# A change to a kernel

A Trainium2 kernel in Tile for eight cores. Each change is traced through the code before it is run; then its result is given, and at the end why.

## The kernel

This version passes the check below. Parts that the changes do not touch are left out, as marked.

~~~python
import concourse.bass as bass
import concourse.tile as tile
from concourse import mybir
BF = mybir.dt.bfloat16
F16 = mybir.dt.float16
F32 = mybir.dt.float32
U32 = mybir.dt.uint32
ALU = mybir.AluOpType
ACT = mybir.ActivationFunctionType
AX = mybir.AxisListType
ET = mybir.EngineType
RG = [list(range(8))]
CORES = ("core_a", "core_b", "hbm")
ROUNDS = 6
def input_shard_spec():
    return {
        "x": (None, CORES, None),
        "L0_ffn_up_w": (CORES, None, None),
        "L0_ffn_up_b": (CORES, None),
        "L0_ffn_gw": (CORES, None, None),
        "L0_ffn_gb": (CORES, None),
        "L0_ffn_down_w": (CORES, None, None),
        "L0_ffn_down_b": (CORES, None),
    }
def kernel(tc, ins, outs):
    nc = tc.nc
    hd = nc.dram_tensor("hd_rows", [4096, 256], F16)
    dd = [nc.dram_tensor(f"dd_rows{e}", [4096, 256], BF) for e in range(2)]
    with tc.sbuf_pool(name="cst", bufs=1) as P, tc.sbuf_pool(name="wk", bufs=2) as W, \
            tc.psum_pool(name="ps", bufs=1) as PS:
        with tc.manual_schedule(engines={ET.PE, ET.Activation, ET.DVE, ET.Pool, ET.SP}):
            body(tc, nc, ins, outs[0], hd, dd, P, W, PS)
def body(tc, nc, ins, out, hd, dd, P, W, PS):
    V, A, G, T, S = nc.vector, nc.scalar, nc.gpsimd, nc.tensor, nc.sync
    BUFS = {"r": 2, "z": 2, "hn": 2, "m": 1, "wt": 1}
    def ps(tag, shape, dt=F32):
        return PS.tile(shape, dt, tag=tag, name=f"ps_{tag}", bufs=BUFS[tag])
    def after(d, target, why):
        tc.add_manual_dep(d.ins, target.ins.name, mybir.DependencyInfo(
            mybir.DependencyClass.Sync, mybir.DependencyReason.DATA), reason=why)
    def rowsplit(ap):
        return ap.rearrange("(c p) f -> p c f", p=128)
    ctx_sb = P.tile([128, 2, 256], BF, name="ctx_sb")
    S.dma_start(out=ctx_sb[:], in_=ins["ctx_1024"][:, :, :].rearrange("(i j) m f -> (j m) i f", i=2))
    x_sb = P.tile([128, 4, 256], BF, name="x_sb")
    for i in range(2):
        S.dma_start(out=x_sb[:, 2 * i:2 * i + 2, :], in_=ins["x"][2 * i:2 * i + 2, :, :].rearrange("b p f -> p b f"))
    wk_sb = P.tile([128, 2, 256], BF, name="wk_sb")
    A.dma_start(out=wk_sb[:], in_=rowsplit(ins["L0_xattn_Wk"][:, :]))
    wq_sb = P.tile([128, 2, 256], BF, name="wq_sb")
    A.dma_start(out=wq_sb[:], in_=rowsplit(ins["L0_xattn_Wq"][:, :]))
    wih_sb = P.tile([128, 6, 256], BF, name="wih_sb")
    whh_sb = P.tile([128, 6, 256], BF, name="whh_sb")
    wv_sb = P.tile([128, 2, 256], BF, name="wv_sb")
    rows = P.tile([16, 128], BF, name="rows")
    S.dma_start(out=rows[0:2, :], in_=ins["L0_xattn_slot_norm_w"][:].rearrange("(c p) -> c p", p=128))
    S.dma_start(out=rows[2:4, :], in_=ins["L0_xattn_input_norm_w"][:].rearrange("(c p) -> c p", p=128))
    S.dma_start(out=rows[4:10, :], in_=ins["L0_xattn_gru_bih"][:].rearrange("(c p) -> c p", p=128))
    S.dma_start(out=rows[10:16, :], in_=ins["L0_xattn_gru_bhh"][:].rearrange("(c p) -> c p", p=128))
    S.dma_start(out=wv_sb[:], in_=rowsplit(ins["L0_xattn_Wv"][:, :]))
    S.dma_start(out=wih_sb[:], in_=rowsplit(ins["L0_xattn_gru_wih"][:, :]))
    S.dma_start(out=whh_sb[:], in_=rowsplit(ins["L0_xattn_gru_whh"][:, :]))
    bhn_row = P.tile([1, 256], BF, name="bhn_row")
    S.dma_start(out=bhn_row[:], in_=ins["L0_xattn_gru_bhh"][512:768].rearrange("(o f) -> o f", o=1))
    g_row = P.tile([1, 2], BF, name="g_row")
    S.dma_start(out=g_row[0:1, 0:1], in_=ins["g_xattn"][:].rearrange("(o f) -> o f", o=1))
    S.dma_start(out=g_row[0:1, 1:2], in_=ins["g_ffn"][:].rearrange("(o f) -> o f", o=1))
    gate_sb = P.tile([16, 256], BF, name="gate_sb")
    S.dma_start(out=gate_sb[:], in_=ins["L0_ffn_gate_w"][:, :])
    shg_sb = P.tile([128, 4, 256], BF, name="shg_sb")
    shu_sb = P.tile([128, 4, 256], BF, name="shu_sb")
    shd_sb = P.tile([128, 2, 512], BF, name="shd_sb")
    S.dma_start(out=shg_sb[:], in_=rowsplit(ins["L0_ffn_sh_gate_w"][:, :]))
    S.dma_start(out=shu_sb[:], in_=rowsplit(ins["L0_ffn_sh_up_w"][:, :]))
    rows2 = P.tile([32, 128], BF, name="rows2")
    db_row = P.tile([1, 2, 256], BF, name="db_row")
    raww = P.tile([128, 2, 2, 8, 256], BF, name="raww", tag="big0")
    upw, gww = raww[:, 0], raww[:, 1]
    dww = P.tile([128, 2, 2, 1024], BF, name="dww", tag="big2")
    wbf = P.tile([128, 512], BF, name="wbf")
    V.memset(wbf[:], 0.0)
    ones32 = P.tile([128, 128], F32, name="ones32")
    G.memset(ones32[:], 1.0)
    id32 = P.tile([128, 128], F32, name="id32")
    G.affine_select(out=id32[:], in_=ones32[:], compare_op=ALU.is_equal, fill=0.0, base=0,
                    pattern=[[-1, 128]], channel_multiplier=1)
    mhalf = P.tile([128, 8], F32, name="mhalf")
    G.memset(mhalf[:], -0.5)
    tiny = P.tile([128, 2], F32, name="tiny")
    V.memset(tiny[:], 0.0)
    A.activation(tiny[:, 0:1], tiny[:, 1:2], ACT.Tanh)
    onesc = P.tile([128, 1], F16, name="onesc")
    V.memset(onesc[:], 1.0)
    onesbf = P.tile([128, 128], BF, name="onesbf")
    V.memset(onesbf[:], 1.0)
    idbf = P.tile([128, 128], BF, name="idbf")
    V.tensor_copy(idbf[:], id32[:])
    id16 = P.tile([128, 128], F16, name="id16")
    V.tensor_copy(id16[:], id32[:])
    idh16 = P.tile([128, 128], F16, name="idh16")
    V.tensor_scalar(idh16[:], id32[:], 0.5, None, op0=ALU.mult)
    ones1 = P.tile([1, 512], BF, name="ones1")
    V.memset(ones1[:], 1.0)
    def keep_warm(n, tag="wt"):
        p = ps(tag, [128, 512])
        for _ in range(n):
            T.matmul(p[:], lhsT=wbf[:, 0:128], rhs=wbf[:], start=True, stop=True)
    keep_warm(7)
    xT = P.tile([128, 2, 512], BF, name="xT")
    pxT = ps("wt", [128, 8, 128], BF)
    for b in range(4):
        for c in range(2):
            T.transpose(pxT[:, 4 * c + b, :], x_sb[:, b, 128 * c:128 * (c + 1)], idbf[:])
    pr = ps("m", [128, 16], BF)
    T.transpose(pr[:], rows[:], idbf[0:16, 0:16])
    cols = P.tile([128, 16], F32, name="cols")
    A.copy(cols[:], pr[:])
    wslot16 = P.tile([128, 2], F32, name="wslot16")
    A.activation(wslot16[:], cols[:, 0:2], ACT.Copy, scale=0.0625)
    junk = P.tile([128, 256], BF, name="junk")
    cs = P.tile([128, 2], F32, name="cs")
    for i in range(2):
        V.scalar_tensor_tensor(junk[:], ctx_sb[:, i, :], 1.0, ctx_sb[:, i, :], op0=ALU.mult, op1=ALU.mult, accum_out=cs[:, i:i + 1])
    vc = P.tile([128, 2], F32, name="vc")
    V.tensor_scalar(vc[:], cs[:], 1.0 / 256, 1e-6, op0=ALU.mult, op1=ALU.add)
    cr = P.tile([128, 2], F32, name="cr")
    G.tensor_tensor(cr[:], vc[:], mhalf[:, 0:2], op=ALU.pow)
    st6 = P.tile([128, 4, 6], F32, name="st6")
    mv = P.tile([128, 4, 2], F32, name="mv")
# ... lines 130 to 133 left out
    vx5t = P.tile([128, 4], F32, name="vx5")
    vx5 = vx5t[:]
    V.tensor_scalar(vx5, mv[:, :, 1], 1e-5, None, op0=ALU.add)
    rstdt = P.tile([128, 4], F32, name="rstd")
    rstd = rstdt[:]
    G.tensor_tensor(rstd, vx5, mhalf[:, 0:4], op=ALU.pow)
    wihT = P.tile([128, 2, 768], BF, name="wihT")
    whhT = P.tile([128, 2, 768], BF, name="whhT")
    def gruT(src, c, tag):
        p = ps(tag, [128, 6, 128], BF)
        for q in range(6):
            T.transpose(p[:, q, :], src[:, q, 128 * c:128 * (c + 1)], idbf[:])
        return p[:].rearrange("p q f -> p (q f)")
    pn = P.tile([128, 2, 256], F16, name="pn")
    for i in range(2):
        A.activation(pn[:, i, :], ctx_sb[:, i, :], ACT.Identity, scale=cr[:, i:i + 1])
    gq = P.tile([128, 2, 256], F16, name="gq")
    pgq = []
    for c in range(2):
# ... lines 153 to 155 left out
        pgq.append(p)
    pp = [ps("r", [128, 256], F16) for c in range(2)]
    for c in range(2):
        for i in range(2):
            T.transpose(pp[c][:, 128 * i:128 * (i + 1)], pn[:, i, 128 * c:128 * (c + 1)], id16[:])
    for c in range(2):
        A.copy(gq[:, c, :], pgq[c][:])
    pnT = P.tile([128, 2, 256], F16, name="pnT")
    for c in range(2):
        A.activation(pnT[:, c, :], pp[c][:], ACT.Identity, scale=cols[:, 2 + c:3 + c])
    V.tensor_copy(xT[:].rearrange("p c f -> p (c f)"), pxT[:].rearrange("p q f -> p (q f)"))
    pwv = ps("hn", [128, 2, 256], BF)
    for c in range(2):
        for q in range(2):
            T.transpose(pwv[:, c, 128 * q:128 * (q + 1)], wv_sb[:, q, 128 * c:128 * (c + 1)], idbf[:])
    at = P.tile([128, 2, 256], F16, name="at")
    for c in range(2):
        p = ps("z", [128, 256])
        for j in range(2):
            T.matmul(p[:], lhsT=gq[:, j, 128 * c:128 * (c + 1)], rhs=pnT[:, j, :], start=j == 0, stop=j == 1)
        A.activation(at[:, c, :], p[:], ACT.Identity, scale=wslot16[:, c:c + 1])
    wvT = P.tile([128, 2, 256], BF, name="wvT")
    A.copy(wvT[:].rearrange("p c f -> p (c f)"), pwv[:].rearrange("p c f -> p (c f)"))
    pwih = [gruT(wih_sb, 0, "hn"), None]
    nmr = P.tile([128, 4], F32, name="nmr")
    V.scalar_tensor_tensor(nmr[:], mv[:, :, 0], -1.0, rstd, op0=ALU.mult, op1=ALU.mult)
    s0 = P.tile([128, 4, 256], F16, name="s0")
    for b in range(3):
        V.tensor_scalar(s0[:, b, :], x_sb[:, b, :], mv[:, b, 0:1], rstd[:, b:b + 1], op0=ALU.subtract, op1=ALU.mult)
    A.activation(s0[:, 3, :], x_sb[:, 3, :], ACT.Identity, bias=nmr[:, 3:4], scale=rstd[:, 3:4])
    ms0 = P.tile([128, 4], F32, name="ms0")
    V.tensor_mul(ms0[:], rstd, rstd)
    V.tensor_mul(ms0[:], ms0[:], mv[:, :, 1])
    V.tensor_scalar(ms0[:], ms0[:], 1e-6, None, op0=ALU.add)
    rs = W.tile([128, 4], F32, name="rs")
    G.tensor_tensor(rs[:], ms0[:], mhalf[:, 0:4], op=ALU.pow)
    VT = P.tile([128, 2, 256], F16, name="VT")
    pvt = ps("z", [128, 2, 256])
    for c in range(2):
        for j in range(2):
            T.matmul(pvt[:, c, :], lhsT=wvT[:, j, 128 * c:128 * (c + 1)], rhs=pnT[:, j, :], start=j == 0, stop=j == 1)
    sl0 = P.tile([128, 2, 512], F16, name="sl0")
    p0 = [ps("r", [128, 2, 256], F16) for q in range(2)]
    for b in range(4):
        for c in range(2):
            T.transpose(p0[b // 2][:, c, 128 * (b % 2):128 * (b % 2 + 1)], s0[:, b, 128 * c:128 * (c + 1)], id16[:])
    A.copy(sl0[:, :, 0:256], p0[0][:])
    V.tensor_copy(wihT[:, 0, :], pwih[0])
    A.copy(sl0[:, :, 256:512], p0[1][:])
    V.tensor_copy(VT[:].rearrange("p c f -> p (c f)"), pvt[:].rearrange("p c f -> p (c f)"))
    sl = sl0
    brz = P.tile([128, 4], F32, name="brz")
    tg = P.tile([128, 2], F32, name="tg")
    blkc = P.tile([128, 2], F32, name="blkc")
    G.memset(blkc[:], 0.0)
    G.memset(blkc[0:64, 0:1], 1.0)
    G.memset(blkc[64:128, 1:2], 1.0)
    m80 = P.tile([128, 8], F32, name="m80")
    G.memset(m80[:], -80.0)
    ablk = P.tile([128, 2, 2, 128], F16, name="ablk")
    G.memset(ablk[:], 0.0)
    vp = P.tile([128, 2, 768], F16, name="vp")
    def zero_piece(k):
        e, i = k // 4, k % 4
        return S.dma_start(out=dd[e][1024 * i:1024 * (i + 1), :].rearrange("(p k a) f -> p k (a f)", p=128, k=4),
                           in_=wbf[:].unsqueeze(1).to_broadcast([128, 4, 512]))
    shgT = P.tile([128, 2, 512], BF, name="shgT")
    shuT = P.tile([128, 2, 512], BF, name="shuT")
    shdT = P.tile([128, 4, 256], BF, name="shdT")
    upT = P.tile([128, 2, 2, 1024], BF, name="upT")
    gwT = P.tile([128, 2, 2, 1024], BF, name="gwT")
    dwT = P.tile([128, 2, 8, 256], BF, name="dwT")
    def filler(name, tag="wt"):
        p = ps(tag, [128, 8, 128], BF)
        flat = p[:].rearrange("p q f -> p (q f)")
        if name in ("shg", "shu"):
            src, dst = (shg_sb, shgT) if name == "shg" else (shu_sb, shuT)
            for c in range(2):
                for q in range(4):
                    T.transpose(p[:, 4 * c + q, :], src[:, q, 128 * c:128 * (c + 1)], idbf[:])
            d = dst[:].rearrange("p c f -> p (c f)")
        elif name == "shd":
            for f in range(4):
                for q in range(2):
                    T.transpose(p[:, 2 * f + q, :], shd_sb[:, q, 128 * f:128 * (f + 1)], idbf[:])
            d = shdT[:].rearrange("p f d -> p (f d)")
        else:
# ... lines 243 to 254 left out
    def values(i):
        for n0, n1 in ((0, 512), (512, 768)):
            p = ps("r" if n0 == 0 else "z", [128, 512])
            for j in range(2):
                T.matmul(p[:, 0:n1 - n0], lhsT=VT[:, j, 128 * i:128 * (i + 1)], rhs=wihT[:, j, n0:n1], start=j == 0, stop=j == 1)
            (V.tensor_copy if i == 0 else A.copy)(vp[:, i, n0:n1], p[:, 0:n1 - n0])
    gw18 = P.tile([128, 2, 18], BF, name="gw18")
    gsq = P.tile([128, 2, 16], BF, name="gsq")
    ax = P.tile([128, 4, 18], F32, name="ax")
    wsum = P.tile([128, 16], F32, name="wsum")
    nrm = P.tile([128, 16], F32, name="nrm")
    lsend = P.tile([128, 8, 10], F32, name="lsend")
    def gate_weights():
        pgt = ps("wt", [128, 2, 16], BF)
        for c in range(2):
            T.transpose(pgt[:, c, :], gate_sb[:, 128 * c:128 * (c + 1)], idbf[0:16, 0:16])
        G.memset(gw18[:, :, 16:18], 1.0 / 256)
        V.tensor_copy(gw18[:, :, 0:16], pgt[:])
        V.scalar_tensor_tensor(gsq[:], gw18[:, :, 0:16], 1.01, gw18[:, :, 0:16], op0=ALU.mult, op1=ALU.mult)
    nsq = P.tile([128, 18], F32, name="nsq")
    def gate_sums():
        pq = ps("z", [128, 6, 18])
        for b in range(4):
            for c in range(2):
                T.matmul(pq[:, b, :], lhsT=xT[:, c, 128 * b:128 * (b + 1)], rhs=gw18[:, c, :], start=c == 0, stop=c == 1)
        for c in range(2):
            T.matmul(pq[:, 4, :], lhsT=onesbf[:], rhs=gw18[:, c, :], start=c == 0, stop=c == 1)
        for c in range(2):
            T.matmul(pq[:, 5, 0:16], lhsT=onesbf[:], rhs=gsq[:, c, :], start=c == 0, stop=c == 1)
        T.matmul(pq[:, 5, 16:18], lhsT=ones1[0:1, 0:128], rhs=g_row[:], start=True, stop=True)
        V.tensor_copy(ax[:], pq[:, 0:4, :])
        V.tensor_copy(wsum[:], pq[:, 4, 0:16])
        V.tensor_scalar(nsq[:], pq[:, 5, :], 1e-30, None, op0=ALU.add)
        A.activation(tg[:], nsq[:, 16:18], ACT.Tanh)
    def gate_norms():
        phalf = P.tile([128, 16], F32, name="phalf")
        G.memset(phalf[:], 0.5)
        G.tensor_tensor(nrm[:], nsq[:, 0:16], phalf[:], op=ALU.pow)
        G.tensor_copy(lsend[:, :, 8:10], nrm[:].rearrange("p (s e) -> p s e", e=2))
    FILL = {
        0: [None, None, None, None, "shg"],
        1: ["shu", "shd", ("u", 0, 0), ("u", 0, 1), ("g", 0, 0)],
        2: [("g", 0, 1), ("d", 0, 0), ("d", 0, 1), ("u", 1, 0), ("u", 1, 1)],
        3: [("g", 1, 0), ("g", 1, 1), ("d", 1, 0), ("d", 1, 1)],
    }
    def fill(it, k):
        if FILL[it][k] is None:
            return lambda: None
        return filler(FILL[it][k])
    sq = None
    rc = {}
    for it in range(3):
        pm = ps("m", [128, 512])
        psc = pm[:, 0:256].rearrange("p (b m) -> p b m", b=4)
        if it > 0:
# ... lines 310 to 313 left out
            ms = W.tile([128, 4], F32, name="ms")
            V.tensor_scalar(ms[:], pm[:, 256:260], 1.0 / 256, 1e-6, op0=ALU.mult, op1=ALU.add)
            rs = W.tile([128, 4], F32, name="rs")
            G.tensor_tensor(rs[:], ms[:], mhalf[:, 0:4], op=ALU.pow)
        for b in range(4):
            for c in range(2):
                T.matmul(psc[:, b, :], lhsT=sl[:, c, 128 * b:128 * (b + 1)], rhs=at[:, c, 64 * b:64 * (b + 1)], start=c == 0, stop=c == 1)
        def hid(tag, f0, c, bias):
            p = ps(tag, [128, 512])
            for j in range(2):
                T.matmul(p[:], lhsT=whhT[:, j, f0 + 128 * c:f0 + 128 * (c + 1)], rhs=sl[:, j, :], start=j == 0, stop=j == 1 and not bias)
            if bias:
                T.matmul(p[:], lhsT=bhn_row[0:1, 128 * c:128 * (c + 1)], rhs=ones1[:], start=False, stop=True)
            return p
        if it == 0:
            pwih[1] = gruT(wih_sb, 1, "hn")
            A.copy(wihT[:, 1, :], pwih[1])
            pwhh = [gruT(whh_sb, c, "hn" if c == 0 else "wt") for c in range(2)]
        else:
            if it == 1:
                gate_sums()
            else:
                routing_consts_a(rc, P, V, id32)
            gr = [hid("r", 0, c, False) for c in range(2)]
            e1 = fill(it, 1)
            e1()
        sc = W.tile([128, 4, 64], F32, name="sc")
        pt = []
        for i in range(2):
            V.tensor_mul(sc[:, 2 * i:2 * i + 2], psc[:, 2 * i:2 * i + 2], rs[:, 2 * i:2 * i + 2].unsqueeze(2).to_broadcast([128, 2, 64]))
        for i in range(2):
            p = ps("m" if i == 0 else "z", [128, 128])
            T.transpose(p[:], sc[:, 2 * i:2 * i + 2, :].rearrange("p b m -> p (b m)"), id32[:])
            pt.append(p)
        st = W.tile([128, 4], F32, name="st")
        ex = W.tile([128, 2, 128], F16, name="ex")
# ... lines 350 to 353 left out
        ev = W.tile([128, 8, 4], F32, name="ev")
        with tc.collective(replica_groups=RG, shared_outs=[ev[:]], sems=1) as cc:
            (sem,) = cc.sems
            inc = cc.remote_dma_broadcast_einops(ev[:], st[:], remote_sem=sem, repeat="R p f -> S p R f")
            cc.wait_inc(sem, inc, acquire=[ev[:]])
        e3 = lambda: None
        if it == 0:
            A.copy(whhT[:, 0, :], pwhh[0])
            V.tensor_copy(whhT[:, 1, :], pwhh[1])
            values(0)
            values(1)
# ... lines 365 to 369 left out
        else:
            if it == 1:
                routing_consts_pool(rc, P, G, ones32)
                gate_norms()
            else:
                routing_consts_b(rc, P, V, id32)
            e2_ = fill(it, 2)
            e2_()
            gn = [hid("hn", 512, c, True) for c in range(2)]
            e3 = fill(it, 3)
            gz = [hid("z", 256, c, False) for c in range(2)]
        dl = W.tile([128, 2, 8], F32, name="dl")
        for i in range(2):
            cmb = V.scalar_tensor_tensor(dl[:, i, :], ev[:, :, i], st[:, i:i + 1], m80[:], op0=ALU.subtract, op1=ALU.max)
        xe = W.tile([128, 2, 8], F32, name="xe")
        A.activation(xe[:], dl[:], ACT.Exp, scale=-1.0)
        e3()
        zs = W.tile([128, 2, 8], F32, name="zs")
        zt = W.tile([128, 2], F32, name="zt")
        for i in range(2):
            V.scalar_tensor_tensor(zs[:, i, :], xe[:, i, :], 1.0, ev[:, :, 2 + i], op0=ALU.mult, op1=ALU.mult, accum_out=zt[:, i:i + 1])
        zi = W.tile([128, 2], F32, name="zi")
        V.reciprocal(zi[:], zt[:])
        fc = W.tile([128, 2, 2], F16, name="fc")
        V.scalar_tensor_tensor(fc[:], zi[:].unsqueeze(2).to_broadcast([128, 2, 2]), 1024.0, blkc[:].unsqueeze(1).to_broadcast([128, 2, 2]), op0=ALU.mult, op1=ALU.mult)
        e2 = W.tile([128, 2, 128], F16, name="e2")
        for i in range(2):
            V.tensor_scalar(e2[:, i, :], ex[:, i, :], zi[:, i:i + 1], 1024.0, op0=ALU.mult, op1=ALU.mult)
        pu_ = ps("m", [128, 512])
        for i in range(2):
            T.matmul(pu_[:, 2 * i:2 * i + 2], lhsT=ex[:, i, :], rhs=fc[:, i, :], start=True, stop=True)
        if it == 0:
            gn.append(hid("hn", 512, 0, True))
        else:
            fill(it, 4)()
        ra = W.tile([128, 4], F32, name="ra")
        V.tensor_scalar(ra[:], pu_[:, 0:4], 1024e-6, None, op0=ALU.add)
        ri = W.tile([128, 4], F16, name="ri")
        with nc.allow_low_precision(reason="fp16 normaliser feeds an fp16 matmul"):
            V.reciprocal(ri[:], ra[:])
        rb = W.tile([128, 4, 64], F16, name="rb")
        V.tensor_copy(rb[:], ri[:].unsqueeze(2).to_broadcast([128, 4, 64]))
        pR = pu_[:, 256:512].rearrange("p (i t) -> p i t", i=2)
        for i in range(2):
            T.matmul(pR[:, i, :], lhsT=rb[:, 2 * i:2 * i + 2, :].rearrange("p j m -> p (j m)"), rhs=id16[:], start=True, stop=True)
        if it == 0:
            gn.append(hid("hn", 512, 1, True))
        for j in range(2):
            V.tensor_mul(ablk[64 * j:64 * (j + 1), :, j, :], e2[64 * j:64 * (j + 1)], pR[64 * j:64 * (j + 1)])
        def gx(p, f0, first):
            for i in range(2):
                T.matmul(p[:, 256 * i:256 * (i + 1)], lhsT=vp[:, i, f0:f0 + 128], rhs=ablk[:, i].rearrange("p j t -> p (j t)"),
                         start=first and i == 0, stop=True, skip_group_check=True)
# ... lines 423 to 443 left out
        def act(name, p, func, bias, scale):
            t = W.tile([128, 512], F16, name=name, bufs=1)
            A.activation(t[:], p[:], func, bias=bias, scale=scale)
            return t
        for c in range(2):
            gx(gr[c], 128 * c, False)
        if it == 0:
            gz = [hid("z", 256, c, False) for c in range(2)]
        for c in range(2):
            gx(gz[c], 256 + 128 * c, False)
        tr = [act(f"tr{c}", gr[c], ACT.Tanh, brz[:, c:c + 1], 0.5) for c in range(2)]
        px_, u = [], []
        for c in range(2):
# ... lines 457 to 459 left out
        for c in range(2):
            t = W.tile([128, 512], F16, name=f"u{c}", bufs=1)
# ... lines 462 to 464 left out
        for c in range(2):
            tz = act(f"tz{c}", gz[c], ACT.Tanh, brz[:, 2 + c:3 + c], 0.5)
            n_.append(act(f"n{c}", px_[c], ACT.Tanh, cols[:, 8 + c:9 + c], 1.0))
            wc = W.tile([128, 512], F16, name=f"wc{c}", bufs=1)
# ... lines 469 to 471 left out
        nsl = W.tile([128, 2, 512], F16, name="sl")
        sq = W.tile([128, 2, 512], F16, name="sq", bufs=1)
        if it == 2:
            xs = W.tile([128, 2, 512], F16, name="xs", bufs=1)
        for c in range(2):
            zc = W.tile([128, 512], F16, name=f"zc{c}", bufs=1)
# ... lines 478 to 485 left out
            else:
                V.tensor_mul(sq[:, 1, :], nsl[:, 1, :], nsl[:, 1, :])
                if it == 2:
                    V.tensor_mul(xs[:, 1, :], nsl[:, 1, :], sl0[:, 1, :])
        if it == 2:
            A.activation(tiny[:, 0:1], tiny[:, 1:2], ACT.Silu)
        if it == 0:
            fill(0, 4)()
        fill(it + 1, 0)()
        sl = nsl
        if it == 1:
            sg2 = P.tile([128, 4], F32, name="sg2")
# ... lines 498 to 507 left out
    pf = ps("hn", [128, 4, 256], F16)
# ... lines 509 to 513 left out
    q = P.tile([128, 4, 20], F32, name="q")
    V.tensor_copy(q[:, :, 16:20], pq[:, :, 16:20])
    v1 = P.tile([128, 4], F32, name="v1")
    V.tensor_mul(v1[:], q[:, :, 16], q[:, :, 16])
    v3 = P.tile([128, 4], F32, name="v3")
    V.scalar_tensor_tensor(v3[:], q[:, :, 19], 1.0 / 256, sg2[:], op0=ALU.mult, op1=ALU.mult)
    v2 = P.tile([128, 4], F32, name="v2")
    V.scalar_tensor_tensor(v2[:], q[:, :, 18], 1.0 / 256, v1[:], op0=ALU.mult, op1=ALU.subtract)
    v4 = P.tile([128, 4], F32, name="v4")
    V.scalar_tensor_tensor(v4[:], v2[:], tg[:, 0:1], v3[:], op0=ALU.mult, op1=ALU.add)
    v5 = P.tile([128, 4], F32, name="v5")
    V.scalar_tensor_tensor(v5[:], v4[:], tg[:, 0:1], vx5, op0=ALU.mult, op1=ALU.add)
    v6 = P.tile([128, 4], F32, name="v6")
    V.tensor_scalar(v6[:], v5[:], 1e-5, None, op0=ALU.max)
    r1 = P.tile([128, 4], F32, name="r1")
    G.tensor_tensor(r1[:], v6[:], mhalf[:, 0:4], op=ALU.pow)
    rl = P.tile([128, 4, 17], F32, name="rl")
    V.scalar_tensor_tensor(rl[:], pq[:, :, 0:17], tg[:, 0:1], ax[:, :, 0:17], op0=ALU.mult, op1=ALU.add)
    mw = P.tile([128, 4, 16], F32, name="mw")
    V.tensor_mul(mw[:], rl[:, :, 16:17].to_broadcast([128, 4, 16]), wsum[:].unsqueeze(1).to_broadcast([128, 4, 16]))
    V.tensor_sub(mw[:], rl[:, :, 0:16], mw[:])
    x1 = P.tile([128, 4, 256], F32, name="x1")
# ... lines 536 to 539 left out
    L = P.tile([128, 8, 10], F32, name="L")
# ... lines 541 to 544 left out
    nm1 = P.tile([128, 4], F32, name="nm1")
    V.scalar_tensor_tensor(nm1[:], rl[:, :, 16], -1.0, r1[:], op0=ALU.mult, op1=ALU.mult)
    h16 = P.tile([128, 4, 256], F16, name="h16")
# ... lines 548 to 552 left out
    for b in range(4):
        lx = W.tile([128, 8, 2, 8], F32, name="lx")
        V.tensor_copy(lx[:], L[:, :, 2 * b:2 * b + 2].unsqueeze(3).to_broadcast([128, 8, 2, 8]))
        T.transpose(plr[b // 2][:, b % 2, :], lx[:].rearrange("p r e j -> p (r e j)"), id32[:])
    lrt = P.tile([128, 512], F32, name="lrt")
# ... lines 558 to 566 left out
    nj = P.tile([128, 2], F32, name="nj")
    nP = P.tile([128, 1], F32, name="nP")
    V.scalar_tensor_tensor(nj[:], em32[:], 16.02, L[:, 0, 8:10], op0=ALU.mult, op1=ALU.mult, accum_out=nP[:])
    stp = P.tile([128, ROUNDS], F32, name="stp")
    V.tensor_scalar(stp[:], c17[:], nP[:, 0:1], None, op0=ALU.mult)
    nstp = P.tile([128, ROUNDS], F32, name="nstp")
    V.tensor_scalar(nstp[:], stp[:], -1.0, None, op0=ALU.mult)
    jD = P.tile([128, ROUNDS], F32, name="jD")
    V.tensor_scalar(jD[:], stp[:], jst0[:, 0:1], None, op0=ALU.mult)
    jA = P.tile([128, ROUNDS], F32, name="jA")
    V.scalar_tensor_tensor(jA[:], stp[:], -8.0, jD[:], op0=ALU.mult, op1=ALU.subtract)
    lo = P.tile([128, 1], F32, name="lo0")
    V.tensor_scalar(lo[:], nP[:], -1.0, None, op0=ALU.mult)
    nlo = nP
    tD = W.tile([128, 1], F32, name="tD")
    tA = W.tile([128, 1], F32, name="tA")
# ... lines 583 to 585 left out
    scr = P.tile([128, 512], F16, name="scr")
    scrA = P.tile([128, 512], BF, name="scrA")
    hT16 = P.tile([128, 2, 512], F16, name="hT16")
    acs = P.tile([128, 4, 512], BF, name="acs")
    x2 = P.tile([128, 4, 256], F32, name="x2")
    pend = []
    def hT_mm():
        pT = ps("hn", [128, 2, 512], F16)
        for c in range(2):
            for b in range(4):
                T.transpose(pT[:, c, 128 * b:128 * (b + 1)], h16[:, b, 128 * c:128 * (c + 1)], id16[:])
        def rest():
            A.copy(hT16[:].rearrange("p c f -> p (c f)"), pT[:].rearrange("p c f -> p (c f)"))
        return rest
    def shared_mm(f):
# ... lines 601 to 605 left out
        def rest():
            sg_ = W.tile([128, 512], F16, name="silu")
            A.activation(sg_[:], pgg[:], ACT.Silu)
            su_ = W.tile([128, 512], F16, name="shup")
            A.copy(su_[:], pu[:])
            G.tensor_mul(acs[:, f, :], su_[:], sg_[:])
        return rest
    pend.append(hT_mm())
    for r in range(ROUNDS):
        ca = W.tile([128, 1], F32, name="ca")
# ... lines 616 to 619 left out
        cd = W.tile([128, 1], F32, name="cd")
# ... lines 621 to 623 left out
        if r < ROUNDS - 1:
            lD = W.tile([128, 1], F32, name="lD")
            V.tensor_scalar(lD[:], jD[:, r + 1:r + 2], lo[:, 0:1], None, op0=ALU.add)
            lA = W.tile([128, 1], F32, name="lA")
            V.tensor_scalar(lA[:], lo[:], -1.0, jA[:, r + 1:r + 2], op0=ALU.mult, op1=ALU.add)
        c16 = W.tile([128, 16], F16, name="c16")
# ... lines 630 to 634 left out
        k16 = W.tile([128, 16], F32, name="k16")
        kk = W.tile([128, 1], F32, name="kk")
        V.tensor_scalar(k16[:], pc[:], 511.5, None, op0=ALU.is_ge, op1=ALU.add, accum_out=kk[:])
        if r < ROUNDS - 1:
            tA = W.tile([128, 1], F32, name="tA")
            V.scalar_tensor_tensor(tA[:], kk[:], nstp[:, r:r + 1], lA[:], op0=ALU.mult, op1=ALU.add)
            tD = W.tile([128, 1], F32, name="tD")
            V.scalar_tensor_tensor(tD[:], kk[:], stp[:, r:r + 1], lD[:], op0=ALU.mult, op1=ALU.add)
        nl = W.tile([128, 1], F32, name="nl")
        V.scalar_tensor_tensor(nl[:], kk[:], stp[:, r:r + 1], lo[:], op0=ALU.mult, op1=ALU.add)
        lo = nl
    lsel = P.tile([128, 2], F32, name="lsel")
# ... lines 647 to 650 left out
    msk = P.tile([128, 2, 32], F16, name="msk")
    vals = P.tile([128, 2, 66], F16, name="vals")
    nvals = P.tile([128, 2, 66], F16, name="nvals")
    V.tensor_copy(vals[:, :, 32:64].rearrange("p e (r b) -> p e r b", r=8), Lv)
    V.tensor_copy(vals[:, :, 64], pidx[:].to_broadcast([128, 2]))
    thr2 = P.tile([128, 2], F32, name="thr2")
# ... lines 657 to 663 left out
    base = P.tile([128, 2], F32, name="base")
    V.tensor_copy(base[:], pb[:])
    endp = P.tile([128, 2], F32, name="endp")
# ... lines 667 to 670 left out
    pvs = []
    fill(3, 3)()
    for e in range(2):
        gb_ = W.tile([128, 512], F16, name="geb")
        ge_ = W.tile([128, 512], F16, name="gee")
# ... lines 676 to 681 left out
        rr = W.tile([128, 4], F32, name="rr")
        V.tensor_sub(rr[:], scst[:], pv[:, :, 65])
        cm = W.tile([128, 4, 32], F32, name="cm")
        V.tensor_tensor(cm[:], pv[:, :, 0:32], rr[:].unsqueeze(2).to_broadcast([128, 4, 32]), op=ALU.is_le)
        tt = P.tile([128, 4], F32, name=f"tt{e}")
        V.tensor_reduce(tt[:], cm[:], axis=AX.X, op=ALU.add)
        ix = P.tile([128, 4], U32, name=f"ix{e}")
# ... lines 689 to 691 left out
        g = P.tile([128, 4, 256], F16, name=f"xg{e}")
# ... lines 693 to 697 left out
        p = ps("hn", [128, 256])
# ... lines 699 to 701 left out
    for e in range(2):
        pv, tt = pvs[e]
        cq = W.tile([128, 4, 32], F32, name="cq")
        V.tensor_tensor(cq[:], it32[:].unsqueeze(1).to_broadcast([128, 4, 32]), tt[:].unsqueeze(2).to_broadcast([128, 4, 32]), op=ALU.is_equal)
        V.tensor_mul(cq[:], cq[:], pv[:, :, 32:64])
        sl_ = W.tile([128, 4], F32, name="sl_")
        V.tensor_reduce(sl_[:], cq[:], axis=AX.X, op=ALU.add)
        sc_ = P.tile([128, 4], F32, name=f"sc_{e}")
# ... lines 710 to 714 left out
    cols2 = P.tile([128, 32], F32, name="cols2")
    V.tensor_copy(cols2[:], pr2[:])
    acb = P.tile([128, 2, 8, 512], BF, name="acb", tag="big1")
    def gathered(e):
        px = [ps("hn", [128, 512], F16) for _ in range(2)]
        xgT = P.tile([128, 2, 512], F16, name=f"xgT{e}")
        for s in range(4):
            for c in range(2):
                T.transpose(px[c][:, 128 * s:128 * (s + 1)], xg[e][:, s, 128 * c:128 * (c + 1)], id16[:])
        V.tensor_copy(xgT[:, 0, :], px[0][:])
        A.copy(xgT[:, 1, :], px[1][:])
        return xgT
    def chunk(e, f, xgT):
        pu, pgg = ps("r", [128, 512]), ps("z", [128, 512])
        for j in range(2):
            T.matmul(pgg[:], lhsT=gwT[:, e, j, 128 * f:128 * (f + 1)], rhs=xgT[:, j, :], start=j == 0, stop=j == 1)
        for j in range(2):
            T.matmul(pu[:], lhsT=upT[:, e, j, 128 * f:128 * (f + 1)], rhs=xgT[:, j, :], start=j == 0, stop=j == 1)
        sg_ = W.tile([128, 512], F16, name="silu")
        A.activation(sg_[:], pgg[:], ACT.Silu, bias=cols2[:, 16 + 8 * e + f:17 + 8 * e + f])
        V.scalar_tensor_tensor(acb[:, e, f, :], pu[:], cols2[:, 8 * e + f:8 * e + f + 1], sg_[:], op0=ALU.add, op1=ALU.mult)
    sep = P.tile([128, 8], F32, name="sep")
    def down(e):
        scat = []
        for s in range(4):
            p = ps("hn", [128, 256])
# ... lines 741 to 743 left out
            y = P.tile([128, 256], BF, name=f"y{e}{s}")
# ... lines 745 to 755 left out
    p0t = P.tile([128, 8, 4, 256], BF, name="part0", tag="big0")
    p1t = P.tile([128, 4, 8, 256], BF, name="part1", tag="big2")
# ... lines 758 to 778 left out
    fin = P.tile([128, 4, 256], BF, name="fin")
    allt = P.tile([128, 4, 8, 256], BF, name="allf", tag="big1")
# ... lines 781 to 795 left out
def routing_consts_pool(rc, P, G, ones32):
    pidx = P.tile([128, 1], F32, name="pidx")
    G.iota(pidx[:], pattern=[[0, 1]], base=0, channel_multiplier=1, allow_small_or_imprecise_dtypes=True)
    it512 = P.tile([128, 512], F16, name="it512")
    G.iota(it512[:], pattern=[[1, 512]], base=0, channel_multiplier=0, allow_small_or_imprecise_dtypes=True)
    it32 = P.tile([128, 32], F32, name="it32")
    G.iota(it32[:], pattern=[[1, 32]], base=0, channel_multiplier=0, allow_small_or_imprecise_dtypes=True)
    scst = P.tile([128, 4], F32, name="scst")
    G.iota(scst[:], pattern=[[128, 4]], base=0, channel_multiplier=1, allow_small_or_imprecise_dtypes=True)
    ustr = P.tile([128, 128], F16, name="ustr")
    G.affine_select(out=ustr[:], in_=ones32[:], compare_op=ALU.is_gt, fill=0.0, base=0, pattern=[[1, 128]], channel_multiplier=-1)
    c17 = P.tile([128, ROUNDS], F32, name="c17")
    for r in range(ROUNDS):
        G.memset(c17[:, r:r + 1], 2.0 * 17.0 ** -(r + 1))
    crow = P.tile([1, 16], BF, name="crow")
    G.memset(crow[0:1, 0:8], 0.0)
    G.memset(crow[0:1, 8:16], 2048.0)
    one32 = P.tile([128, 32], F16, name="one32")
    G.memset(one32[:], 1.0)
    rc["pool"] = pidx, it512, it32, scst, ustr, c17, crow, one32
def routing_consts_a(rc, P, V, id32):
    jm32 = P.tile([128, 8], F32, name="jm32")
    V.tensor_reduce(jm32[:], id32[:].rearrange("p (q j) -> p j q", j=8), axis=AX.X, op=ALU.add)
    jmh = P.tile([128, 8], F32, name="jmh")
    V.tensor_scalar(jmh[:], jm32[:], 0.5, None, op0=ALU.mult)
    em32 = P.tile([128, 2], F32, name="em32")
    V.tensor_reduce(em32[:], id32[:].rearrange("p (r e j) -> p e r j", e=2, j=8), axis=AX.XY, op=ALU.add)
    rc["a"] = jm32, jmh, em32
def routing_consts_b(rc, P, V, id32):
    jm32, jmh, em32 = rc["a"]
    it32 = rc["pool"][2]
    j1 = P.tile([128, 1], F32, name="j1")
    jt = P.tile([128, 8], F32, name="jt")
    V.tensor_mul(jt[:], jm32[:], it32[:, 0:8])
    V.tensor_reduce(j1[:], jt[:], axis=AX.X, op=ALU.add)
    V.tensor_scalar(j1[:], j1[:], 1.0, None, op0=ALU.add)
    emat = P.tile([128, 8, 2, 8], F16, name="emat")
    V.tensor_copy(emat[:], em32[:].unsqueeze(1).unsqueeze(3).to_broadcast([128, 8, 2, 8]))
    esel = P.tile([128, 2], F32, name="esel")
    V.tensor_copy(esel[:, 0:1], id32[:, 0:1])
    V.tensor_copy(esel[:, 1:2], id32[:, 8:9])
    rc["b"] = j1, emat, esel
~~~

## The check

Each version is built for the chip and then run in the instruction-level simulator with its race detector on. The run must end, and the outputs must be finite and agree with the reference within bounds. A version can fail by a data race, a semaphore race, a deadlock, NaN or inf, wrong values, a read of memory that it has not written, or a refusal by the build. The simulator fills memory that was never written with NaN and refuses most reads of bytes that still belong to an earlier tile. Tile gives a tile its slot at its first write; tiles of one tag take their slots in the order in which the code first writes them, while other ready work may be reordered; a deadlock over slots is found when the kernel is built.

## Change 1, to the kernel above

~~~diff
--- before.py
+++ after.py
@@ -1,3 +1,4 @@
+import math
 import concourse.bass as bass
 import concourse.tile as tile
 from concourse import mybir
@@ -52,14 +53,15 @@
     wih_sb = P.tile([128, 6, 256], BF, name="wih_sb")
     whh_sb = P.tile([128, 6, 256], BF, name="whh_sb")
     wv_sb = P.tile([128, 2, 256], BF, name="wv_sb")
-    rows = P.tile([16, 128], BF, name="rows")
+    rows = P.tile([4, 128], BF, name="rows")
+    rowsb = P.tile([12, 128], BF, name="rowsb")
     S.dma_start(out=rows[0:2, :], in_=ins["L0_xattn_slot_norm_w"][:].rearrange("(c p) -> c p", p=128))
     S.dma_start(out=rows[2:4, :], in_=ins["L0_xattn_input_norm_w"][:].rearrange("(c p) -> c p", p=128))
-    S.dma_start(out=rows[4:10, :], in_=ins["L0_xattn_gru_bih"][:].rearrange("(c p) -> c p", p=128))
-    S.dma_start(out=rows[10:16, :], in_=ins["L0_xattn_gru_bhh"][:].rearrange("(c p) -> c p", p=128))
     S.dma_start(out=wv_sb[:], in_=rowsplit(ins["L0_xattn_Wv"][:, :]))
     S.dma_start(out=wih_sb[:], in_=rowsplit(ins["L0_xattn_gru_wih"][:, :]))
     S.dma_start(out=whh_sb[:], in_=rowsplit(ins["L0_xattn_gru_whh"][:, :]))
+    S.dma_start(out=rowsb[0:6, :], in_=ins["L0_xattn_gru_bih"][:].rearrange("(c p) -> c p", p=128))
+    S.dma_start(out=rowsb[6:12, :], in_=ins["L0_xattn_gru_bhh"][:].rearrange("(c p) -> c p", p=128))
     bhn_row = P.tile([1, 256], BF, name="bhn_row")
     S.dma_start(out=bhn_row[:], in_=ins["L0_xattn_gru_bhh"][512:768].rearrange("(o f) -> o f", o=1))
     g_row = P.tile([1, 2], BF, name="g_row")
@@ -106,17 +108,6 @@
         for _ in range(n):
             T.matmul(p[:], lhsT=wbf[:, 0:128], rhs=wbf[:], start=True, stop=True)
     keep_warm(7)
-    xT = P.tile([128, 2, 512], BF, name="xT")
-    pxT = ps("wt", [128, 8, 128], BF)
-    for b in range(4):
-        for c in range(2):
-            T.transpose(pxT[:, 4 * c + b, :], x_sb[:, b, 128 * c:128 * (c + 1)], idbf[:])
-    pr = ps("m", [128, 16], BF)
-    T.transpose(pr[:], rows[:], idbf[0:16, 0:16])
-    cols = P.tile([128, 16], F32, name="cols")
-    A.copy(cols[:], pr[:])
-    wslot16 = P.tile([128, 2], F32, name="wslot16")
-    A.activation(wslot16[:], cols[:, 0:2], ACT.Copy, scale=0.0625)
     junk = P.tile([128, 256], BF, name="junk")
     cs = P.tile([128, 2], F32, name="cs")
     for i in range(2):
@@ -148,70 +139,69 @@
     for i in range(2):
         A.activation(pn[:, i, :], ctx_sb[:, i, :], ACT.Identity, scale=cr[:, i:i + 1])
     gq = P.tile([128, 2, 256], F16, name="gq")
-    pgq = []
     for c in range(2):
         p = ps("z", [128, 256])
         for j in range(2):
             T.matmul(p[:], lhsT=wk_sb[:, j, 128 * c:128 * (c + 1)], rhs=wq_sb[:, j, :], start=j == 0, stop=j == 1)
-        pgq.append(p)
+        V.tensor_copy(gq[:, c, :], p[:])
+    cols = P.tile([128, 16], F32, name="cols")
+    wslot16 = P.tile([128, 2], F32, name="wslot16")
+    pr = ps("m", [128, 4], BF)
+    T.transpose(pr[:], rows[:], idbf[0:4, 0:4])
     pp = [ps("r", [128, 256], F16) for c in range(2)]
     for c in range(2):
         for i in range(2):
             T.transpose(pp[c][:, 128 * i:128 * (i + 1)], pn[:, i, 128 * c:128 * (c + 1)], id16[:])
-    for c in range(2):
-        A.copy(gq[:, c, :], pgq[c][:])
+    A.copy(cols[:, 0:4], pr[:])
+    A.activation(wslot16[:], cols[:, 0:2], ACT.Copy, scale=0.0625)
     pnT = P.tile([128, 2, 256], F16, name="pnT")
     for c in range(2):
         A.activation(pnT[:, c, :], pp[c][:], ACT.Identity, scale=cols[:, 2 + c:3 + c])
-    V.tensor_copy(xT[:].rearrange("p c f -> p (c f)"), pxT[:].rearrange("p q f -> p (q f)"))
-    pwv = ps("hn", [128, 2, 256], BF)
+    pwv = ps("wt", [128, 2, 256], BF)
     for c in range(2):
         for q in range(2):
             T.transpose(pwv[:, c, 128 * q:128 * (q + 1)], wv_sb[:, q, 128 * c:128 * (c + 1)], idbf[:])
+    wvT = P.tile([128, 2, 256], BF, name="wvT")
+    A.copy(wvT[:].rearrange("p c f -> p (c f)"), pwv[:].rearrange("p c f -> p (c f)"))
     at = P.tile([128, 2, 256], F16, name="at")
     for c in range(2):
         p = ps("z", [128, 256])
         for j in range(2):
             T.matmul(p[:], lhsT=gq[:, j, 128 * c:128 * (c + 1)], rhs=pnT[:, j, :], start=j == 0, stop=j == 1)
         A.activation(at[:, c, :], p[:], ACT.Identity, scale=wslot16[:, c:c + 1])
-    wvT = P.tile([128, 2, 256], BF, name="wvT")
-    A.copy(wvT[:].rearrange("p c f -> p (c f)"), pwv[:].rearrange("p c f -> p (c f)"))
-    pwih = [gruT(wih_sb, 0, "hn"), None]
-    nmr = P.tile([128, 4], F32, name="nmr")
-    V.scalar_tensor_tensor(nmr[:], mv[:, :, 0], -1.0, rstd, op0=ALU.mult, op1=ALU.mult)
     s0 = P.tile([128, 4, 256], F16, name="s0")
-    for b in range(3):
+    for b in range(4):
         V.tensor_scalar(s0[:, b, :], x_sb[:, b, :], mv[:, b, 0:1], rstd[:, b:b + 1], op0=ALU.subtract, op1=ALU.mult)
-    A.activation(s0[:, 3, :], x_sb[:, 3, :], ACT.Identity, bias=nmr[:, 3:4], scale=rstd[:, 3:4])
     ms0 = P.tile([128, 4], F32, name="ms0")
-    V.tensor_mul(ms0[:], rstd, rstd)
-    V.tensor_mul(ms0[:], ms0[:], mv[:, :, 1])
-    V.tensor_scalar(ms0[:], ms0[:], 1e-6, None, op0=ALU.add)
+    G.tensor_mul(ms0[:], rstd, rstd)
+    G.tensor_mul(ms0[:], ms0[:], mv[:, :, 1])
+    G.tensor_scalar(ms0[:], ms0[:], 1e-6, None, op0=ALU.add)
     rs = W.tile([128, 4], F32, name="rs")
     G.tensor_tensor(rs[:], ms0[:], mhalf[:, 0:4], op=ALU.pow)
+    sl0 = P.tile([128, 2, 512], F16, name="sl0")
+    p0 = [ps("r", [128, 2, 256], F16) for q in range(2)]
+    for b in range(2):
+        for c in range(2):
+            T.transpose(p0[0][:, c, 128 * b:128 * (b + 1)], s0[:, b, 128 * c:128 * (c + 1)], id16[:])
+    pwih = [gruT(wih_sb, 0, "hn")]
+    for b in range(2):
+        for c in range(2):
+            T.transpose(p0[1][:, c, 128 * b:128 * (b + 1)], s0[:, 2 + b, 128 * c:128 * (c + 1)], id16[:])
     VT = P.tile([128, 2, 256], F16, name="VT")
     pvt = ps("z", [128, 2, 256])
     for c in range(2):
         for j in range(2):
             T.matmul(pvt[:, c, :], lhsT=wvT[:, j, 128 * c:128 * (c + 1)], rhs=pnT[:, j, :], start=j == 0, stop=j == 1)
-    sl0 = P.tile([128, 2, 512], F16, name="sl0")
-    p0 = [ps("r", [128, 2, 256], F16) for q in range(2)]
-    for b in range(4):
-        for c in range(2):
-            T.transpose(p0[b // 2][:, c, 128 * (b % 2):128 * (b % 2 + 1)], s0[:, b, 128 * c:128 * (c + 1)], id16[:])
     A.copy(sl0[:, :, 0:256], p0[0][:])
-    V.tensor_copy(wihT[:, 0, :], pwih[0])
-    A.copy(sl0[:, :, 256:512], p0[1][:])
-    V.tensor_copy(VT[:].rearrange("p c f -> p (c f)"), pvt[:].rearrange("p c f -> p (c f)"))
+    V.tensor_copy(sl0[:, :, 256:512], p0[1][:])
+    A.copy(VT[:].rearrange("p c f -> p (c f)"), pvt[:].rearrange("p c f -> p (c f)"))
+    A.copy(wihT[:, 0, :], pwih[0])
+    xT = P.tile([128, 2, 512], BF, name="xT")
     sl = sl0
     brz = P.tile([128, 4], F32, name="brz")
     tg = P.tile([128, 2], F32, name="tg")
-    blkc = P.tile([128, 2], F32, name="blkc")
-    G.memset(blkc[:], 0.0)
-    G.memset(blkc[0:64, 0:1], 1.0)
-    G.memset(blkc[64:128, 1:2], 1.0)
-    m80 = P.tile([128, 8], F32, name="m80")
-    G.memset(m80[:], -80.0)
+    eps4 = P.tile([1, 4], F32, name="eps4")
+    G.memset(eps4[:], 1024e-6)
     ablk = P.tile([128, 2, 2, 128], F16, name="ablk")
     G.memset(ablk[:], 0.0)
     vp = P.tile([128, 2, 768], F16, name="vp")
@@ -234,6 +224,11 @@
                 for q in range(4):
                     T.transpose(p[:, 4 * c + q, :], src[:, q, 128 * c:128 * (c + 1)], idbf[:])
             d = dst[:].rearrange("p c f -> p (c f)")
+        elif name == "xT":
+            for c in range(2):
+                for b in range(4):
+                    T.transpose(p[:, 4 * c + b, :], x_sb[:, b, 128 * c:128 * (c + 1)], idbf[:])
+            d = xT[:].rearrange("p c f -> p (c f)")
         elif name == "shd":
             for f in range(4):
                 for q in range(2):
@@ -292,10 +287,10 @@
         G.tensor_tensor(nrm[:], nsq[:, 0:16], phalf[:], op=ALU.pow)
         G.tensor_copy(lsend[:, :, 8:10], nrm[:].rearrange("p (s e) -> p s e", e=2))
     FILL = {
-        0: [None, None, None, None, "shg"],
-        1: ["shu", "shd", ("u", 0, 0), ("u", 0, 1), ("g", 0, 0)],
-        2: [("g", 0, 1), ("d", 0, 0), ("d", 0, 1), ("u", 1, 0), ("u", 1, 1)],
-        3: [("g", 1, 0), ("g", 1, 1), ("d", 1, 0), ("d", 1, 1)],
+        0: [None, None, None, None, "xT"],
+        1: ["shg", "shu", "shd", ("u", 0, 0), ("u", 0, 1)],
+        2: [("g", 0, 0), ("g", 0, 1), ("d", 0, 0), ("d", 0, 1), ("u", 1, 0)],
+        3: [("u", 1, 1), ("g", 1, 0), ("g", 1, 1), ("d", 1, 0), ("d", 1, 1)],
     }
     def fill(it, k):
         if FILL[it][k] is None:
@@ -326,21 +321,21 @@
                 T.matmul(p[:], lhsT=bhn_row[0:1, 128 * c:128 * (c + 1)], rhs=ones1[:], start=False, stop=True)
             return p
         if it == 0:
-            pwih[1] = gruT(wih_sb, 1, "hn")
-            A.copy(wihT[:, 1, :], pwih[1])
-            pwhh = [gruT(whh_sb, c, "hn" if c == 0 else "wt") for c in range(2)]
+            pwih.append(gruT(wih_sb, 1, "hn"))
+            prb = ps("wt", [128, 12], BF)
+            T.transpose(prb[:], rowsb[:], idbf[0:12, 0:12])
         else:
             if it == 1:
                 gate_sums()
             else:
                 routing_consts_a(rc, P, V, id32)
-            gr = [hid("r", 0, c, False) for c in range(2)]
-            e1 = fill(it, 1)
-            e1()
+            gr = [hid("r", 0, 0, False)]
         sc = W.tile([128, 4, 64], F32, name="sc")
         pt = []
         for i in range(2):
             V.tensor_mul(sc[:, 2 * i:2 * i + 2], psc[:, 2 * i:2 * i + 2], rs[:, 2 * i:2 * i + 2].unsqueeze(2).to_broadcast([128, 2, 64]))
+        if it == 0:
+            V.tensor_copy(wihT[:, 1, :], pwih[1])
         for i in range(2):
             p = ps("m" if i == 0 else "z", [128, 128])
             T.transpose(p[:], sc[:, 2 * i:2 * i + 2, :].rearrange("p b m -> p (b m)"), id32[:])
@@ -356,10 +351,14 @@
             (sem,) = cc.sems
             inc = cc.remote_dma_broadcast_einops(ev[:], st[:], remote_sem=sem, repeat="R p f -> S p R f")
             cc.wait_inc(sem, inc, acquire=[ev[:]])
-        e3 = lambda: None
+        stb = W.tile([128, 2], F32, name="stb")
+        V.tensor_scalar(stb[:], st[:, 0:2], -10.0 * math.log(2.0), None, op0=ALU.add)
+        e1 = e2_ = e3 = lambda: None
         if it == 0:
+            pwhh = [gruT(whh_sb, c, "hn") for c in range(2)]
             A.copy(whhT[:, 0, :], pwhh[0])
             V.tensor_copy(whhT[:, 1, :], pwhh[1])
+            V.tensor_copy(cols[:, 4:16], prb[:])
             values(0)
             values(1)
             gate_weights()
@@ -373,47 +372,49 @@
                 gate_norms()
             else:
                 routing_consts_b(rc, P, V, id32)
+            gr.append(hid("r", 0, 1, False))
+            e1 = fill(it, 1)
+            e1()
+            gn = [hid("hn", 512, 0, True)]
+        pu_ = ps("m", [128, 512])
+        T.matmul(pu_[:, 0:4], lhsT=ones32[0:1, :], rhs=eps4[:], start=True, stop=False, skip_group_check=True)
+        xe = W.tile([128, 2, 8], F32, name="xe")
+        for i in range(2):
+            cmb = A.activation(xe[:, i, :], ev[:, :, i], ACT.Exp, bias=stb[:, i:i + 1], scale=-1.0)
+        if it > 0:
             e2_ = fill(it, 2)
             e2_()
-            gn = [hid("hn", 512, c, True) for c in range(2)]
-            e3 = fill(it, 3)
-            gz = [hid("z", 256, c, False) for c in range(2)]
-        dl = W.tile([128, 2, 8], F32, name="dl")
-        for i in range(2):
-            cmb = V.scalar_tensor_tensor(dl[:, i, :], ev[:, :, i], st[:, i:i + 1], m80[:], op0=ALU.subtract, op1=ALU.max)
-        xe = W.tile([128, 2, 8], F32, name="xe")
-        A.activation(xe[:], dl[:], ACT.Exp, scale=-1.0)
-        e3()
+            gn.append(hid("hn", 512, 1, True))
         zs = W.tile([128, 2, 8], F32, name="zs")
         zt = W.tile([128, 2], F32, name="zt")
         for i in range(2):
-            V.scalar_tensor_tensor(zs[:, i, :], xe[:, i, :], 1.0, ev[:, :, 2 + i], op0=ALU.mult, op1=ALU.mult, accum_out=zt[:, i:i + 1])
+            V.scalar_tensor_tensor(zs[:, i, :], xe[:, i, :], 1e30, ev[:, :, 2 + i], op0=ALU.min, op1=ALU.mult, accum_out=zt[:, i:i + 1])
+        zh = W.tile([128, 2], F16, name="zh")
         zi = W.tile([128, 2], F32, name="zi")
+        with nc.allow_low_precision(reason="fp16 weights of an fp16 matmul"):
+            V.reciprocal(zh[:], zt[:])
         V.reciprocal(zi[:], zt[:])
-        fc = W.tile([128, 2, 2], F16, name="fc")
-        V.scalar_tensor_tensor(fc[:], zi[:].unsqueeze(2).to_broadcast([128, 2, 2]), 1024.0, blkc[:].unsqueeze(1).to_broadcast([128, 2, 2]), op0=ALU.mult, op1=ALU.mult)
         e2 = W.tile([128, 2, 128], F16, name="e2")
         for i in range(2):
-            V.tensor_scalar(e2[:, i, :], ex[:, i, :], zi[:, i:i + 1], 1024.0, op0=ALU.mult, op1=ALU.mult)
-        pu_ = ps("m", [128, 512])
-        for i in range(2):
-            T.matmul(pu_[:, 2 * i:2 * i + 2], lhsT=ex[:, i, :], rhs=fc[:, i, :], start=True, stop=True)
+            V.tensor_scalar(e2[:, i, :], ex[:, i, :], zi[:, i:i + 1], None, op0=ALU.mult)
+        for i in range(2):
+            for j in range(2):
+                T.matmul(pu_[:, 2 * i + j:2 * i + j + 1], lhsT=ex[64 * j:64 * (j + 1), i, :], rhs=zh[64 * j:64 * (j + 1), i:i + 1],
+                         start=False, stop=True, skip_group_check=True)
+        rb = W.tile([128, 4, 64], F16, name="rb")
+        with nc.allow_low_precision(reason="fp16 normaliser feeds an fp16 matmul"):
+            V.reciprocal(rb[:], pu_[:, 0:4].unsqueeze(2).to_broadcast([128, 4, 64]))
         if it == 0:
             gn.append(hid("hn", 512, 0, True))
         else:
-            fill(it, 4)()
-        ra = W.tile([128, 4], F32, name="ra")
-        V.tensor_scalar(ra[:], pu_[:, 0:4], 1024e-6, None, op0=ALU.add)
-        ri = W.tile([128, 4], F16, name="ri")
-        with nc.allow_low_precision(reason="fp16 normaliser feeds an fp16 matmul"):
-            V.reciprocal(ri[:], ra[:])
-        rb = W.tile([128, 4, 64], F16, name="rb")
-        V.tensor_copy(rb[:], ri[:].unsqueeze(2).to_broadcast([128, 4, 64]))
+            gz = [hid("z", 256, 0, False)]
         pR = pu_[:, 256:512].rearrange("p (i t) -> p i t", i=2)
         for i in range(2):
             T.matmul(pR[:, i, :], lhsT=rb[:, 2 * i:2 * i + 2, :].rearrange("p j m -> p (j m)"), rhs=id16[:], start=True, stop=True)
         if it == 0:
             gn.append(hid("hn", 512, 1, True))
+        else:
+            gz.append(hid("z", 256, 1, False))
         for j in range(2):
             V.tensor_mul(ablk[64 * j:64 * (j + 1), :, j, :], e2[64 * j:64 * (j + 1)], pR[64 * j:64 * (j + 1)])
         def gx(p, f0, first):
@@ -449,6 +450,8 @@
             gx(gr[c], 128 * c, False)
         if it == 0:
             gz = [hid("z", 256, c, False) for c in range(2)]
+        else:
+            e3 = fill(it, 3)
         for c in range(2):
             gx(gz[c], 256 + 128 * c, False)
         tr = [act(f"tr{c}", gr[c], ACT.Tanh, brz[:, c:c + 1], 0.5) for c in range(2)]
@@ -489,8 +492,8 @@
                     V.tensor_mul(xs[:, 1, :], nsl[:, 1, :], sl0[:, 1, :])
         if it == 2:
             A.activation(tiny[:, 0:1], tiny[:, 1:2], ACT.Silu)
-        if it == 0:
-            fill(0, 4)()
+        e3()
+        fill(it, 4)()
         fill(it + 1, 0)()
         sl = nsl
         if it == 1:
@@ -670,6 +673,7 @@
     idx, scor, xg = [], [], []
     pvs = []
     fill(3, 3)()
+    fill(3, 4)()
     for e in range(2):
         gb_ = W.tile([128, 512], F16, name="geb")
         ge_ = W.tile([128, 512], F16, name="gee")
~~~

### Trace

1. The diff in order.
- `import math`.
- `rows` becomes [4,128]. A new `rowsb` [12,128] is loaded on the SP queue, after `whh_sb`.
- The early `xT`, `pr` and `cols` block goes.
- `gq` is evacuated by V. `pr` is [128,4] in tag `m`. `pwv` moves from `hn` to `wt`.
- `nmr` goes and V writes all four blocks of `s0`. `ms0` moves to G. `p0`, `pvt` and `pwih` are reordered.
- `blkc` and `m80` go and `eps4` [1,4] comes.
- `filler` gains "xT" and FILL shifts by one place.
- In the loop, `prb` [128,12] sits in `wt`, both `pwhh` in `hn`, and `hid` calls move.
- `stb`, `xe`, `zh`, `pu_` and `rb` are rewritten. `e3()` moves late. `fill(3, 4)` is added.

2. Who writes `cols`? `A.copy(cols[:, 0:4], pr[:])` precedes `wslot16` and `pnT`, which read columns 0 to 3. Columns 4 to 15 come from `V.tensor_copy(cols[:, 4:16], prb[:])`. Old rows 4..9 were bih and 10..15 bhh; new `rowsb` rows 0..5 and 6..11 land in the same columns. Printed readers such as `cols[:, 8 + c:9 + c]` follow. The `brz` writer is left out; the printed readers of `brz` are later in the loop. The column numbering closes this.

3. Prologue slots. `wt` (one slot): `keep_warm`, `pwv`, `prb`, then `pgt`. `pwv` is freed by the `wvT` copy, issued before `prb`. `prb` is freed by the V copy before `gate_weights()`. `m` (one slot): `pr` is freed by `A.copy`, then `pm`. `z` (two): two `gq` tiles freed by V, two `at` tiles freed by A, then `pvt`. `r`: `pp` is freed by `pnT`, then `p0`. No later tile is needed to free an earlier one.

4. Does `hn` cycle in trip 0? Slot 0 holds `pwih[0]`, freed by `A.copy(wihT[:, 0, :], pwih[0])` before the loop. Slot 1 holds `pwih[1]`, freed by `V.tensor_copy(wihT[:, 1, :], pwih[1])`, written after the `sc` products. V needs `psc` and `rs` first, which come from earlier PE and G work. Both `pwhh` follow, are copied by A and V, and `gn` takes the slots. The order runs forward only.

5. `s0` and `rs`: V reads `mv` and `rstd` as before. `G.tensor_mul(ms0[:], rstd, rstd)` touches only SBUF, so the Trainium skill's ban on GpSimd access to PSUM is not met. The chained G operations are tracked by tile access. `nmr`, `blkc`, `m80`, `dl` and `fc` have no remaining printed reader.

6. Is `xT` written before `gate_sums()`? `FILL[0][4]` is "xT", run by `fill(it, 4)()` at the end of trip 0; `gate_sums()` runs in trip 1. The transposes put block (c,b) at 4c+b, matching `p c f` with f = 128b onward. The tail of `filler` that copies to `d` is partly left out. 8×128 bf16 is 2 KiB, one bank.

7. FILL by hand. Trip 0: xT, then `fill(1,0)` shg. Trip 1: shu, shd, u00, u01, then g00. Trip 2: g01, d00, d01, u10, then `fill(3,0)` u11. `fill(3,3)` is d10 and the added `fill(3,4)` is d11, before `gathered`, `chunk` and `down` are called. g10 and g11 depend on calls in omitted lines, whose indices stay valid. `wt` in trip 1: `e1()` runs at once, `e2_()` at once, then `e3 = fill(it, 3)` fills and `e3()` empties it before `fill(it, 4)`. No other printed `wt` write lies between. The last dww and raww fills precede `part0` and `part1`.

8. `m` and `z` in later trips. `pu_` is now first written by the eps matmul, after `pt[0]`, whose consumers making `st` and `ex` are in code before it. `z` in trip 1 sees `pq`, `pt[1]`, `gz[0]`, `gz[1]`; `pq` is freed by the copies in `gate_sums`, and the old `gz` by that trip's Tanh. `gr[1]` and `gn` keep their order within their tags.

9. Arithmetic. Old `xe` is exp(st−ev), capped at exp(80). The new bias is st − 10 ln 2, so below the old cap `xe` is the old value over 1024. `zt` is then 1024 times smaller, and its reciprocal already holds the 1024 that `e2` and `fc` multiplied in. `eps4` is 1024e-6, the same epsilon as `ra`. `zh` has the magnitude `fc` had in fp16. The scales agree.

10. Written bits in `pu_`. The eps matmul, `start=True`, clears the bank and sets columns 0..3 to 1024e-6. Four matmuls with `start=False` hit columns 0,1,2,3 once each, so each adds. `rb` reads columns 0:4 before the `pR` matmuls need it; their `start=True` clears bits but not data, and nothing adds to columns 0:4 afterwards. `ones32[0:1, :]` and `eps4` are both fp32, written by G, shapes [1,128] and [1,4].

11. Do the half-height matmuls equal the old mask? `ex[64j:64(j+1), i, :]` with `zh` on the same partitions sums only block j, as `blkc` did. Start partitions 0 and 64 are legal row positions, and stationary and moving operands agree.

12. Could those matmuls collide? j=0 uses rows 0–63 and j=1 rows 64–127, both into `pu_`'s bank and all four quadrants. The Trainium skill's PSUM page says different row tiles must not write one bank at once, and that one to two columns give silently wrong sums. The destinations are distinct columns, so no address is written twice after eps; the hazard is the bank alone. Matmuls do start and complete in program order by the TensorE page, but that page also lets row tiles overlap, so order alone does not close it on silicon. Whether the simulator reports this between two instructions of one queue is not settled by the printed lines. It stays an open risk.

13. `rb` is a reciprocal of one PSUM input with a zero step, output fp16 in SBUF, inside `allow_low_precision`; so is `zh`. `bias=stb[:, i:i + 1]` is fp32 [128,1], written by V before A reads it. `ev` is now first read by A; `acquire=[ev[:]]` covers the tile and V reads it later. `cmb` is still an instruction; its use is not printed.

14. Weighing. Slots, values and written bits close. The riskiest new access is the pair of row tiles adding into one `pu_` bank; distinct columns and `start=False` after the eps matmul close the values, and same-queue order most likely satisfies the detector. The forecast is a pass, with a bank conflict as the chief alternative.

Verdict before the run: it passes the check (chance of passing: 69 in 100).

### Result

The version failed with a data race.

~~~text
concourse.bass_interp.WorkerRaceCondition: Worker process crashed during simulation: 1 (exit code 1), 2 (exit code 1), 3 (exit code 1), 4 (exit code 1), 5 (exit code 1), 6 (exit code 1), 7 (exit code 1), 8 (exit code 1)
Worker 1 raised bass_rust.PsumBankConflict: PSUM bank conflict (core 0): PE WRITE(ps_m_387) and the earlier PE WRITE(ps_m_387) both use PSUM bank 3, partitions 0-31, and nothing orders them: the earlier instruction is PE instruction #171 and engine PE is only synchronized with PE instructions through #160. PSUM collision: two Tensor Engine matmuls from different row tiles (stationary operands at SBUF partitions 0 and 64, tiling mode 64x128) write the same PSUM bank quadrant (partitions 0-127 and 0-127) without ordering. The PE array runs different row tiles of one tiling mode concurrently; on  [cut]
Prior Instruction I-403 :  PE Matmult wait:S[DVE_88]>=44 out=[dt.float32@ps_m_387_set:[[512, 128], [1, 1]]] in=[dt.float16@zh_396_set:[[2, 64], [1, 1]], dt.float16@ex_327_set:[[256, 64], [1, 128]]] start_tensor_calc=False stop_tensor_calc=True tile_size=(64, 128) tile_position=(0, 0) ldweights=False  layer=timed_kernel
Current Instruction I-404 :  PE Matmult out=[dt.float32@ps_m_387_set+1:[[512, 128], [1, 1]]] in=[dt.float16@zh_396_set+128:[[2, 64], [1, 1]], dt.float16@ex_327_set+16384:[[256, 64], [1, 128]]] start_tensor_calc=False stop_tensor_calc=True tile_size=(64, 128) tile_position=(64, 0) ldweights=False  layer=timed_kernel
Prior Instruction Traceback:
File "kernel.py", line 33, in kernel
body(tc, nc, ins, outs[0], hd, dd, P, W, PS)
File "kernel.py", line 402, in body
T.matmul(pu_[:, 2 * i + j:2 * i + j + 1], lhsT=ex[64 * j:64 * (j + 1), i, :], rhs=zh[64 * j:64 * (j + 1), i:i + 1],
~~~

## Why change 1 failed

Another version passed the same check. Against the failing version:

~~~diff
--- before.py
+++ after.py
@@ -200,6 +200,8 @@
     sl = sl0
     brz = P.tile([128, 4], F32, name="brz")
     tg = P.tile([128, 2], F32, name="tg")
+    zh = P.tile([128, 2, 2], F16, name="zh")
+    G.memset(zh[:], 0.0)
     eps4 = P.tile([1, 4], F32, name="eps4")
     G.memset(eps4[:], 1024e-6)
     ablk = P.tile([128, 2, 2, 128], F16, name="ablk")
@@ -389,18 +391,16 @@
         zt = W.tile([128, 2], F32, name="zt")
         for i in range(2):
             V.scalar_tensor_tensor(zs[:, i, :], xe[:, i, :], 1e30, ev[:, :, 2 + i], op0=ALU.min, op1=ALU.mult, accum_out=zt[:, i:i + 1])
-        zh = W.tile([128, 2], F16, name="zh")
         zi = W.tile([128, 2], F32, name="zi")
         with nc.allow_low_precision(reason="fp16 weights of an fp16 matmul"):
-            V.reciprocal(zh[:], zt[:])
+            for j in range(2):
+                V.reciprocal(zh[64 * j:64 * (j + 1), :, j], zt[64 * j:64 * (j + 1), :])
         V.reciprocal(zi[:], zt[:])
         e2 = W.tile([128, 2, 128], F16, name="e2")
         for i in range(2):
             V.tensor_scalar(e2[:, i, :], ex[:, i, :], zi[:, i:i + 1], None, op0=ALU.mult)
         for i in range(2):
-            for j in range(2):
-                T.matmul(pu_[:, 2 * i + j:2 * i + j + 1], lhsT=ex[64 * j:64 * (j + 1), i, :], rhs=zh[64 * j:64 * (j + 1), i:i + 1],
-                         start=False, stop=True, skip_group_check=True)
+            T.matmul(pu_[:, 2 * i:2 * i + 2], lhsT=ex[:, i, :], rhs=zh[:, i, :], start=False, stop=True, skip_group_check=True)
         rb = W.tile([128, 4, 64], F16, name="rb")
         with nc.allow_low_precision(reason="fp16 normaliser feeds an fp16 matmul"):
             V.reciprocal(rb[:], pu_[:, 0:4].unsqueeze(2).to_broadcast([128, 4, 64]))
~~~

The cause is the split of the normaliser matmul into two row halves: `lhsT=ex[64 * j:64 * (j + 1), i, :], rhs=zh[64 * j:64 * (j + 1), i:i + 1]`, all writing `pu_`. With 64 stationary rows the tool shows `tile_size=(64, 128)`, `tile_position=(0, 0)` for I-403 (j=0) and `(64, 0)` for I-404 (j=1). Those are different row tiles of one tiling mode. Both write bank 3, partitions 0-127, one column apart, and I-404 carries no wait.

The deciding rule is on the Trainium skill's PSUM page and in the message: different row tiles must not write one bank × quadrant at once, and software must order them. Distinct columns do not help, since a bank is one RAM.

The repair takes the j loop off the matmuls. `zh` becomes [128, 2, 2], zeroed by `G.memset(zh[:], 0.0)`, and only the diagonal halves are filled by `V.reciprocal(zh[64 * j:64 * (j + 1), :, j], ...)`. One matmul with all 128 rows per i then gives both columns, so the sum is no longer split over two row tiles. This is a cure.

The hazard is real on trn2: for two row tiles in one bank × quadrant the same page measured silently wrong sums at 1-2 fp32 columns per matmul, and these write one. This kernel on a chip: not run.

The trace in hindsight. Step 12 found the pair, rows 0–63 and 64–127 into one bank of `pu_`, and cited the right rule and its effect. It then left it as "an open risk", because whether the simulator reports two instructions of one queue was "not settled". Step 14 went further and assumed "same-queue order most likely satisfies the detector". The PSUM page's warning is expressly about two TensorE writes, which always share a queue, so queue order cannot be the cure. Tile gives two TensorE accesses to one bank of one tile, with no other engine's access to that bank between them, queue order and nothing more, and that does not order different row tiles of one tiling mode. The slice `64 * j:64 * (j + 1)` with nothing between the two matmuls that makes PE wait for the first to finish decided it before the run.

Step 14's "distinct columns ... close the values" is also wrong: the page says that a different address in the same bank × quadrant still collides, and it measured silently wrong sums for two row tiles at one to two columns. Step 11 checked that the half-height operands are legal and equal the mask, and that holds.

To carry over. When a change splits a matmul's contraction into partition slices starting at 0 and 64, check whether slices of one tiling mode write the same PSUM bank and quadrants; TensorE queue order and disjoint columns do not make that safe.
